# A change to a kernel

A Trainium2 kernel in raw Bass. Each change is traced through the code before it is run; then its result is given, and at the end why.

## The inputs

The reference program's inputs, by name, type and shape:

~~~text
L0_attn_x: float32 [8, 256, 128]
L0_attn_Wq: float32 [128, 128]
L0_attn_bq: float32 [128]
L0_attn_Wk: float32 [128, 128]
L0_attn_bk: float32 [128]
L0_attn_Wv: float32 [128, 128]
L0_attn_bv: float32 [128]
L0_attn_Wo: float32 [128, 128]
L0_attn_bo: float32 [128]
L0_ffn_router_w: float32 [8, 128]
L0_ffn_router_bias: float32 [8]
L0_ffn_sw1: float32 [128, 256]
L0_ffn_sw3: float32 [128, 256]
L0_ffn_sw2: float32 [256, 128]
L0_ffn_ew1: float32 [8, 128, 128]
L0_ffn_ew2: float32 [8, 128, 128]
~~~

## The kernel

This version passes the check below. Parts that the changes do not touch are left out, as marked.

~~~python
from contextlib import ExitStack
import numpy as np
import concourse.bass as bass
from concourse import mybir
F32 = mybir.dt.float32
F32R = mybir.dt.float32r
ALU = mybir.AluOpType
ACT = mybir.ActivationFunctionType
AX = mybir.AxisListType
P = 128
NB, S = 8, 256
H, HD = 16, 8
TOK = NB * S
NTILE = TOK // P
GT = 512
NG = TOK // GT
TPG = GT // P
QT = S // P
NT = 4
HPS = 4
NHALF = NB * NT * QT
NMAX = 3
NE = 8
PIECES = 16
NSH = 2
NSHARED = NG * NSH
SHARED = range(NE, NE + NSHARED)
NWHOLE = NG * (NSH + NE) - 2
NUNITS = NWHOLE + 4
NHB = 4
VW = HD + 1
ROWS = 32
COPIES = ((1, 0, 0), (0, 0, 1))
NC = 4
WARM = 10
SHIFT_D = (0, 4)
NDIRECT = 2 * NT
SCALE = float(np.float32(1.0) / np.sqrt(np.float32(HD)))
EPS = 1e-5
SPLIT = 512 + NE * P
W1, W3, E1, W2, E2, RW = 0, 256, 512, 512 + NE * P, 512 + NE * P + 256, 512 + 2 * NE * P + 256
WCOLS = RW + NE
class Slot:
    def __init__(self, s=None, m=None):
        self.s, self.m, self.pv, self.jobs = s, m, [], []
def lay_out_slots():
# ... lines 47 to 49 left out
    for n, job in ((0, ("first", 0)), (0, ("first", 1)), (0, ("high", 0)), (1, ("first", 2)),
                   (2, ("first", 3)), (2, ("first", 4)), (3, ("first", 5)), (4, ("first", 6)), (5, ("first", 7)), (7, ("k", 1)),
                   (8, ("v", 1)), (8, ("store", (1, 1))), (9, ("q", 1)), (9, ("store", (1, 0))), (10, ("shift", 0)),
                   (10, ("v", 0)), (11, ("k", 2)), (12, ("q", 2)), (12, ("split rw", 0))):
        slots[n].jobs.append(job)
# ... lines 55 to 64 left out
    for p in (NHALF - 2, NHALF - 1):
        at[p + 2].pv.append(p)
    def put(s, *jobs):
        at[s].jobs += jobs
    put(0, ("store", (2, 1)), ("store", (2, 0)), ("load w", 0))
    put(3, ("bo", 0))
    for n in range(NG):
        put(5 + 2 * n, ("add bo", n))
    for n, job in ((0, ("v", 2)), (1, ("v", 3)), (7, ("k", 3)), (8, ("store", (3, 1))), (9, ("q", 3)), (11, ("store", (3, 0)))):
        put(n, job)
    for n in range(PIECES):
        put(15 + n, ("split w", n))
    for b in range(1, NB):
        slot = next(n for n in range(len(slots)) if slots[n].m == 8 * b + 7) + 2
        slots[slot].jobs.insert(0, ("shift", b))
    for slot in slots:
        if slot.m is not None and slot.m % 8 == 7:
            slot.jobs.insert(0, ("tops", slot.m // 8))
    route = (("route0", 1), ("sig", 2), ("route1", 3), ("route2", 4), ("route3", 6), ("rank", 8), ("route4", 9), ("den", 10),
             ("route5", 11))
    for b in range(NB - 1):
        first = 8 * (b + 1)
        for kind, n in (("norm", 2), ("attT", 3), ("wo", 4), ("y", 5), ("yT", 9)):
            put(first + n, (kind, b))
        if b < NB - 2:
            put(first + 14, ("router0", b))
            put(first + 15, ("router", b))
        if b % 2:
            for kind, n in route:
                put(first + 15 + n, (kind, b // 2))
            if b // 2 < 2:
                put(first + 32 - 3 * (b // 2), ("combT", b // 2))
                put(first + 34 - 3 * (b // 2), ("load gates", b // 2))
    for u in range(NUNITS):
        put(NHALF + u, ("unit", u))
        put(NHALF + u + 2, ("down", u))
    for n, job in ((2, ("norm", NB - 1)), (4, ("attT", NB - 1)), (5, ("wo", NB - 1)), (5, ("y", NB - 1)), (8, ("router0", NB - 2)),
                   (8, ("router", NB - 2)), (10, ("yT", NB - 1)), (12, ("router0", NB - 1)), (12, ("router", NB - 1)),
                   (13, ("combT", 2)), (15, ("load gates", 2)), (24, ("combT", 3)), (26, ("load gates", 3))):
        put(NHALF + n, job)
    for kind, n in route:
        put(NHALF + 12 + n, (kind, NG - 1))
    for f in range(len(FIN)):
        s = NHALF + fin_last(f)
        put(s + 3, ("accT", f))
        put(s + (3 if fin_last(f) == NWHOLE + 1 else 4), ("finT", f))
        put(s + (7 if f == NG - 1 else 8), ("norm2", f))
    for slot in slots:
        slot.jobs += [("rstd2", n) for kind, n in slot.jobs if kind == "finT"]
    return slots
def group_of(u):
    if u in SHARED:
        return divmod(u - SHARED.start, NSH)
    e = u if u < NE else u - NSHARED - (2 if u >= NWHOLE + 2 else 0)
    return e // NE, NSH + e % NE
def cols_of(u):
    if u < NWHOLE:
        return slice(0, GT)
    return slice(0, GT // 2) if u < NWHOLE + 2 else slice(GT // 2, GT)
def first_of(g):
    return min(u for u in range(NUNITS) if group_of(u)[0] == g)
def last_of(g):
    return max(u for u in range(NUNITS) if group_of(u)[0] == g)
FIN = [(g, 0, TPG) for g in range(NG - 1)] + [(NG - 1, t, t + TPG // 2) for t in (0, TPG // 2)]
def fin_last(f):
    return last_of(f) if f < NG - 1 else NWHOLE + 1 + 2 * (f - NG + 1)
def build_layer(nc, x, x_t, w_attn, w_first, b_first, b_rows, w_ffn, out):
    ctx = ExitStack()
    with ctx:
        def sb(name, shape, dt=F32):
            return ctx.enter_context(nc.sbuf_tensor(name, shape, dt))
        def sem(name):
            return ctx.enter_context(nc.semaphore(name))
        gate_dram = nc.dram_tensor("gate_scratch", (NG, NE, GT), F32, kind="Internal").ap()
# ... lines 139 to 176 left out
        rsum = sb("rsum", [P, QT * H // 2, 2])
        att = sb("att", [P, QT, P])
# ... lines 179 to 204 left out
        ring = [ctx.enter_context(nc.psum_tensor(f"ring{i}", [P, 512], F32)) for i in range(2)]
        max_bank = [ctx.enter_context(nc.psum_tensor(f"max_bank{i}", [P, 512], F32)) for i in range(NMAX)]
        pv_bank = ctx.enter_context(nc.psum_tensor("pv_bank", [P, 512], F32))
        misc_bank = ctx.enter_context(nc.psum_tensor("misc_bank", [P, 512], F32))
        sum_bank = ctx.enter_context(nc.psum_tensor("sum_bank", [P, 512], F32))
        first_bank = [ring[0], ring[1], pv_bank, sum_bank]
        acc_bank = [sum_bank] + max_bank
        xt_loaded = [sem(f"xt_loaded{n}") for n in range(NG + 1)]
        stack_set = sem("stack_set")
        x_loaded, wa_loaded, brow_loaded, rw_loaded, wf_loaded = (
            sem("x_loaded"), sem("wa_loaded"), sem("brow_loaded"), sem("rw_loaded"), sem("wf_loaded"))
        w1_loaded = [sem(f"w1_loaded{n}") for n in range(3)]
        first_cols_loaded = sem("first_cols_loaded")
        ident_set, earlier_set, v_ones_set = sem("ident_set"), sem("earlier_set"), sem("v_ones_set")
        first_proj, first_read, first_dve, first_pool = sem("first_proj"), sem("first_read"), sem("first_dve"), sem("first_pool")
        qk_hi_made, qk_lo_made = sem("qk_hi_made"), sem("qk_lo_made")
        stack_stored = [[sem(f"stack_stored{u}_{i}") for i in range(2)] for u in range(NG)]
        shift_loaded = [sem(f"shift_loaded{i}") for i in range(2)]
        max_scores, max_taken, top_split = sem("max_scores"), sem("max_taken"), sem("top_split")
        scores_made, probs_made, pv_made, pv_taken = sem("scores_made"), sem("probs_made"), sem("pv_made"), sem("pv_taken")
        misc_made, misc_act, misc_dve = sem("misc_made"), sem("misc_act"), sem("misc_dve")
        dve_chain, pool_chain = sem("dve_chain"), sem("pool_chain")
        xb_made, stats_made, y_made, yt_made = sem("xb_made"), sem("stats_made"), sem("y_made"), sem("yt_made")
        route_dve, route_pool = sem("route_dve"), sem("route_pool")
        gate_stored = sem("gate_stored")
        gates_loaded = [sem(f"gates_loaded{i}") for i in range(2)]
        rw_split, w_hi_made, w_split = sem("rw_split"), sem("w_hi_made"), sem("w_split")
        up_made, act_made, sh_read, hid_dve, down_made = (
            sem("up_made"), sem("act_made"), sem("sh_read"), sem("hid_dve"), sem("down_made"))
        acc_taken, fin_stats, fin_rstd, fin_out = sem("acc_taken"), sem("fin_stats"), sem("fin_rstd"), sem("fin_out")
        out_stored = sem("out_stored")
        slots = lay_out_slots()
        tail = next(n for n, slot in enumerate(slots) if ("unit", 0) in slot.jobs)
        first_s = next(n for n, slot in enumerate(slots) if slot.s == 0)
        TAKER = {"k": "act", "q": "act", "v": "act", "bo": "dve", "shift": "act", "norm": "dve", "attT": "act", "wo": "dve",
                 "yT": "act", "router": "act", "combT": "act", "third": "hid", "finT": "dve"}
        def taker(u):
            return TAKER[u[0]]
        uses, bank_of, before = [], {}, {}
        latest, rotation = {}, 0
        early_bank = {("v", 1): (ring[1], 6), ("v", 0): (pv_bank, 7)}
        for n, slot in enumerate(slots):
            banks = ([misc_bank, sum_bank] if n < first_s else [misc_bank] if n < tail else [misc_bank, max_bank[2]] if n < tail + 3
                     else [misc_bank, pv_bank, max_bank[2]] if n < tail + 14 else [misc_bank, pv_bank])
            for kind, u in slot.jobs:
                use = ("third", u) if kind == "unit" and u in SHARED else (kind, u)
                if use[0] not in TAKER:
                    continue
                uses.append(use)
                if use in early_bank:
                    bank_of[use] = early_bank[use][0]
                    continue
                bank = banks[rotation % len(banks)]
                rotation += 1
                before[use], bank_of[use], latest[bank.name] = latest.get(bank.name), bank, use
        made = {u: sum(w[0] != "third" for w in uses[:i + 1]) for i, u in enumerate(uses)}
        taken = {u: sum(taker(w) == taker(u) for w in uses[:i + 1]) for i, u in enumerate(uses)}
        staged = [u for u in uses if u[0] in ("q", "k")]
        ring_of, ring_before, ring_latest, n_scores, n_units = {}, {}, {}, 0, 0
        for slot in slots:
            for use in ([("scores", 2 * slot.s), ("scores", 2 * slot.s + 1)] if slot.s is not None else []) + [
                    job for job in slot.jobs if job[0] == "unit"]:
                if use[0] == "scores":
                    bank, n_scores = (ring + [sum_bank])[n_scores % 3], n_scores + 1
                else:
                    bank, n_units = ring[n_units % 2], n_units + 1
                ring_of[use], ring_before[use], ring_latest[bank.name] = bank, ring_latest.get(bank.name), use
        def s_heads(s):
            return (0, 1) if s % 2 == 0 else (2, 3)
        def m_heads(m):
            return (2, 3) if m % 2 == 0 else (0, 1)
        def misc_of(u):
            return bank_of[u]
        def acc_parts(g, cols):
            if g < NG - 1:
                return [(acc_bank[g], cols)]
            halves = [(acc_bank[g], slice(0, GT // 2)), (acc_bank[0], slice(GT // 2, GT))]
            return halves if cols == slice(0, GT) else [h for h in halves if h[1] == cols]
        def wait_hid(eng, u):
            eng.wait_ge(hid_dve, u + 1)
        def wait_taken(eng, u):
            if taker(u) == "hid":
                wait_hid(eng, u[1])
            else:
                eng.wait_ge({"act": misc_act, "dve": misc_dve}[taker(u)], taken[u])
        def wait_bank(eng, u):
            if u in early_bank:
                eng.wait_ge(first_read, early_bank[u][1])
            elif before[u] is not None:
                wait_taken(eng, before[u])
            elif bank_of[u] in max_bank:
                eng.wait_ge(max_taken, 2 * NHALF)
            elif bank_of[u] is pv_bank:
                eng.wait_ge(pv_taken, 2 * NB)
            elif bank_of[u] is sum_bank:
                eng.wait_ge(first_read, NDIRECT)
        def wait_stored(eng, u):
            for i in range(2):
                eng.wait_ge(stack_stored[u][i], 16 * len(COPIES[i]) * NT)
        def wait_first(eng, n):
            eng.wait_ge(*((first_dve, 1) if n == 0 else (first_pool, n)))
        def copy_rows(eng, u, i):
            k = staged.index(("qk"[i], u))
            eng.wait_ge(stack_set, 2)
            for c in sorted(range(len(COPIES[i])), key=lambda c: COPIES[i][c]):
                part = COPIES[i][c]
                eng.wait_ge(qk_lo_made if part else qk_hi_made, k + 1)
                for t in range(NT):
                    eng.dma_start(stacks[i][c:P:NC, t, tokens(u)].bitcast(F32),
                                  parts[u % 2][ROWS * t:ROWS * (t + 1), i, part, :].bitcast(F32)).then_inc(
                                      stack_stored[u][i], 16)
        def link(eng, chain, count, ins):
            count[0] += 1
            ins.then_inc(chain, 1)
            eng.wait_ge(chain, count[0])
        def tokens(g):
            return slice(g * GT, (g + 1) * GT)
        def tiles(g):
            return slice(g * TPG, (g + 1) * TPG)
        block = ctx.enter_context(nc.Block())
        @block.sync
        def _(sp):
# ... lines 327 to 329 left out
            for n, cols in enumerate(x_cols):
# ... lines 331 to 335 left out
                if n == 1:
                    sp.dma_start(brow[:, :], b_rows.to_broadcast([P, P + NE])).then_inc(brow_loaded, 16)
            for g in range(NG):
                sp.dma_start(xs[:, tiles(g), :], xg[:, tiles(g), :]).then_inc(x_loaded, 16)
            for slot in slots:
                for kind, n in slot.jobs:
                    if kind == "load w":
                        sp.dma_start(wf[:, :], w_ffn[:, 0:RW]).then_inc(wf_loaded, 16)
                    if kind == "load gates":
# ... lines 345 to 352 left out
                        src = gate_dram.rearrange("(o g) e t -> o g (e t)", o=1)[:, n, :]
                        sp.dma_start(gates_mem[:, n % 2, :], src.to_broadcast([P, NE * GT])).then_inc(gates_loaded[n % 2], 16)
                    if kind == "store" and n != (1, 0):
                        copy_rows(sp, *n)
# ... lines 357 to 366 left out
        def _(pool):
            cnt = [0]
            def chain(ins):
                link(pool, pool_chain, cnt, ins)
            chain(pool.memset(ident[:, :], 0.0))
            pool.affine_select(out=ident[:, :], in_=ident[:, :], compare_op=ALU.not_equal, fill=1.0, base=0,
                               pattern=[[-1, P]], channel_multiplier=1).then_inc(ident_set, 1)
            pool.memset(qstack[:, :, GT:].bitcast(F32), 0.0).then_inc(stack_set, 1)
            pool.memset(v_parts[:, :, 0:3:2, HD:VW], 1.0).then_inc(v_ones_set, 1)
            pool.memset(v_parts[:, :, 1, :], 0.0).then_inc(v_ones_set, 1)
            pool.memset(minus_half[:, :], -0.5)
# ... lines 378 to 382 left out
            for slot in slots:
                for kind, n in slot.jobs:
                    if kind == "tops":
                        pool.wait_ge(max_taken, 16 * (n + 1))
                        if n >= 2:
                            pool.wait_ge(misc_made, made["shift", n - 2])
                        tops = top[:, n % 2, :, :, :].rearrange("p j t q -> p j (t q)")
                        hi, lo = (top_parts[:, n % 2, :, i, :, :].rearrange("p j t q -> p j (t q)") for i in range(2))
# ... lines 391 to 393 left out
                    if kind == "split rw":
                        pool.wait_ge(rw_loaded, 16)
                        chain(pool.tensor_scalar(rw_parts[:, 0, :], rw[:, :], 1.0, None, ALU.mult))
                        pool.tensor_tensor(rw_parts[:, 1, :], rw[:, :], rw_parts[:, 0, :].bitcast(F32),
                                           ALU.subtract).then_inc(rw_split, 1)
                    if kind == "split w":
                        if n == 0:
                            pool.wait_ge(wf_loaded, 16)
                        c = cuts[n]
                        pool.tensor_scalar(wf_hi[:, c], wf[:, c], 1.0, None, ALU.mult).then_inc(w_hi_made, 1)
                        pool.wait_ge(w_hi_made, n + 1)
                        pool.tensor_tensor(wf_lo[:, c], wf[:, c], wf_hi[:, c].bitcast(F32), ALU.subtract).then_inc(w_split, 1)
                    if kind == "first" and n:
                        batch, t = divmod(n, NT)
                        pool.wait_ge(first_read, n + 1)
                        for i in range(2):
                            ins = pool.tensor_tensor(stacks[i][:, t, batch * S:(batch + 1) * S], first_raw[:, n % 2, i, :], first_high[:, n % 2, i, :],
                                                     ALU.subtract)
                        ins.then_inc(first_pool, 1)
                    if kind == "store" and n == (1, 0):
                        copy_rows(pool, *n)
                    if kind in ("q", "k"):
                        i = "qk".index(kind)
                        part = parts[n % 2]
                        wait_taken(pool, (kind, n))
                        if n >= 3:
                            wait_stored(pool, n - 2)
                        pool.tensor_tensor(part[:, i, 1, :], qk[:, i, :], part[:, i, 0, :].bitcast(F32),
                                           ALU.subtract).then_inc(qk_lo_made, 1)
                    if kind == "add bo":
                        if n == 0:
                            wait_taken(pool, ("bo", 0))
                            pool.wait_ge(x_loaded, 16 * NG)
                        pool.tensor_tensor(xs[:, tiles(n), :], xs[:, tiles(n), :],
                                           bo_all[:, None, :].to_broadcast([P, TPG, P]), ALU.add).then_inc(xb_made, 1)
                    if kind == "y":
                        pool.wait_ge(stats_made, n + 1)
                        chain(pool.tensor_scalar(rstd1[:, :], mv1[:, :, 1], EPS, None, ALU.add))
                        chain(pool.tensor_tensor(rstd1[:, :], rstd1[:, :], minus_half[:, 0:QT], ALU.pow))
                        for t in range(QT):
                            ins = pool.tensor_scalar(xs[:, QT * n + t, :], res1[:, t, :], mv1[:, t, 0:1],
                                                     rstd1[:, t:t + 1], ALU.subtract, ALU.mult)
                        ins.then_inc(y_made, 1)
                    if kind == "yT":
                        wait_taken(pool, (kind, n))
                        c = slice(n * S, (n + 1) * S)
                        chain(pool.tensor_scalar(yt_hi[:, c], yt_raw[:, n % 2, :], 1.0, None, ALU.mult))
                        pool.tensor_tensor(yt_lo[:, c], yt_raw[:, n % 2, :], yt_hi[:, c].bitcast(F32), ALU.subtract).then_inc(yt_made, 1)
                    if kind == "rstd2":
                        pool.wait_ge(fin_stats, n + 1)
                        t = slice(*FIN[n][1:])
                        chain(pool.tensor_scalar(rstd2[:, t], mv2[:, t, 1], EPS, None, ALU.add))
                        pool.tensor_tensor(rstd2[:, t], rstd2[:, t], minus_half[:, t], ALU.pow).then_inc(fin_rstd, 1)
                    if kind == "route0":
                        wait_taken(pool, ("router", 2 * n + 1))
                        pool.tensor_scalar(expl[:, :, :], expl[:, :, :], 1.0, None, ALU.add).then_inc(route_pool, 1)
                    if kind == "route1":
                        pool.wait_ge(route_dve, 3 * n + 1)
                        chain(pool.tensor_tensor(sel[:, :, :], sig[:, :, :],
                                                 brow[:, None, P:].to_broadcast([P, TPG, NE]), ALU.add))
                        for t in range(TPG):
                            ins = pool.tensor_tensor(diff[:, t, :, :], sel[:, t, None, :].to_broadcast([P, NE, NE]),
                                                     sel[:, t, :, None].to_broadcast([P, NE, NE]), ALU.subtract)
                        chain(ins)
                    if kind == "route2":
                        if n == 0:
                            pool.wait_ge(earlier_set, 1)
                        pool.tensor_scalar(tie[:, :, :, :], diff[:, :, :, :], 0.0, None, ALU.is_equal)
                        chain(pool.tensor_scalar(diff[:, :, :, :], diff[:, :, :, :], 0.0, None, ALU.is_gt))
                    if kind == "route3":
                        for t in range(TPG):
                            ins = pool.tensor_tensor(tie[:, t, :, :], tie[:, t, :, :], earlier[:, :, :], ALU.mult)
                        chain(ins)
                        pool.tensor_tensor(diff[:, :, :, :], diff[:, :, :, :], tie[:, :, :, :],
                                           ALU.add).then_inc(route_pool, 1)
                    if kind == "route4":
                        pool.wait_ge(route_dve, 3 * n + 2)
                        chain(pool.tensor_scalar(mask[:, :, :], rank[:, :, :], 1.5, None, ALU.is_lt))
                        pool.tensor_tensor(picked[:, :, :], mask[:, :, :], sig[:, :, :], ALU.mult).then_inc(route_pool, 1)
                    if kind == "route5":
                        pool.wait_ge(route_dve, 3 * n + 3)
# ... lines 475 to 481 left out
                        if n:
                            pool.wait_ge(misc_made, made["combT", n - 1])
                        pool.tensor_tensor(comb[:, :, :], picked[:, :, :], mask[:, :, :], ALU.add).then_inc(route_pool, 1)
        @block.scalar
        def _(act):
# ... lines 487 to 494 left out
            for slot in slots:
# ... lines 496 to 506 left out
                for p in slot.pv:
                    if p % 4 == 3:
                        act.wait_ge(pv_made, p + 1)
                        n = p // 4
                        if n >= 4:
                            act.wait_ge(misc_made, made["norm", n // 2 - 2])
                        nc.scalar.copy(att_raw[:, n // 2 % 2, n % 2, :], pv_bank[:, 0:S]).then_inc(pv_taken, 1)
                for kind, b in slot.jobs:
                    if TAKER.get(kind) == "act":
# ... lines 516 to 518 left out
                    if kind == "first":
                        batch, t = divmod(b, NT)
                        bank = first_bank[b % 4]
                        act.wait_ge(first_proj, b + 1)
                        if b == 0:
# ... lines 524 to 526 left out
                        for i in range(2):
                            c = slice(i * NT + t, i * NT + t + 1)
                            if b:
                                nc.scalar.activation(first_raw[:, b % 2, i, :], bank[:, i * S:(i + 1) * S], ACT.Identity,
                                                     bias=b1[:, c])
                            ins = nc.scalar.activation(first_high[:, b % 2, i, :].bitcast(F32R), bank[:, i * S:(i + 1) * S],
                                                       ACT.Identity, bias=b1_low[:, c], scale=low_rows[:, i:i + 1])
                        ins.then_inc(first_read, 1)
                    if kind in ("q", "k"):
# ... lines 536 to 538 left out
                        if b >= 3:
                            wait_stored(act, b - 2)
                        nc.scalar.activation(parts[b % 2][:, i, 0, :], misc[:, :], ACT.Identity,
                                             bias=bqkv[:, i:i + 1]).then_inc(qk_hi_made, 1)
                        if b >= 2:
                            act.wait_ge(qk_lo_made, staged.index((kind, b - 1)) + 1)
                        nc.scalar.activation(qk[:, i, :], misc[:, :], ACT.Identity, bias=bqkv[:, i:i + 1]).then_inc(misc_act, 1)
                    if kind == "v":
                        nc.scalar.copy(v_parts[:, b * TPG * H // 2:(b + 1) * TPG * H // 2, 0:3:2, 0:HD],
                                       misc[:, :].rearrange("p (n k d) -> p n k d", k=2, d=HD)).then_inc(misc_act, 1)
                    if kind == "shift":
                        if b >= 2:
                            act.wait_ge(shift_loaded[b % 2], 16 * (b // 2))
                        nc.scalar.copy(top_rows[:, b % 2, :], misc[0:2 * NT * HPS, 0:S]).then_inc(misc_act, 1)
                        wait_taken(act, (kind, b))
                        r = [NC * d + NC - 1 for d in SHIFT_D]
                        act.dma_start(qstack[r[0]:P:r[1] - r[0], :, b * S:(b + 1) * S].bitcast(F32),
                                      top_rows[:, b % 2, :].bitcast(F32)).then_inc(shift_loaded[b % 2], 16)
                    if kind == "attT":
                        nc.scalar.copy(att_t[:, :], misc[:, 0:S]).then_inc(misc_act, 1)
                    if kind == "yT":
                        if b >= 2:
                            act.wait_ge(yt_made, b - 1)
                        nc.scalar.copy(yt_raw[:, b % 2, :], misc[:, 0:S]).then_inc(misc_act, 1)
                    if kind == "router":
                        if b % 2 == 0 and b:
                            act.wait_ge(route_dve, 3 * (b // 2) - 2)
                        nc.scalar.activation(expl[:, QT * (b % 2):QT * (b % 2) + QT, :],
                                             misc[:, 0:QT * NE].rearrange("p (t e) -> p t e", e=NE), ACT.Exp,
                                             scale=-1.0).then_inc(misc_act, 1)
                    if kind == "combT":
                        if b:
                            act.wait_ge(gate_stored, 16 * b)
                        nc.scalar.copy(comb_t[:, :], misc[0:NE, :]).then_inc(misc_act, 1)
                    if kind == "unit":
                        act.wait_ge(up_made, b + 1)
                        if b >= 2:
                            wait_hid(act, b - 2)
                        bank, c = ring_of[kind, b], cols_of(b)
                        if b in SHARED:
                            nc.scalar.activation(act_out[:, b % 2, :], bank[:, :], ACT.Tanh, scale=0.5).then_inc(act_made, 1)
                        else:
                            nc.scalar.activation(act_out[:, b % 2, c], bank[:, c], ACT.Gelu).then_inc(act_made, 1)
                    if kind == "accT":
                        g, t0, t1 = FIN[b]
                        act.wait_ge(down_made, fin_last(b) + 1)
                        if g and t0 == 0:
                            act.wait_ge(misc_made, made["finT", g - 1])
                        [(bank, c)] = acc_parts(g, slice(t0 * P, t1 * P))
                        nc.scalar.copy(acc_t[:, c], bank[:, c]).then_inc(acc_taken, 1)
        @block.vector
        def _(dve):
            cnt = [0]
            def chain(ins):
                link(dve, dve_chain, cnt, ins)
            dve.memset(kstack[:, :, GT:].bitcast(F32), 1.0).then_inc(stack_set, 1)
            for slot in slots:
# ... lines 596 to 603 left out
                                          max_bank[(2 * m + r) % NMAX][:, :].rearrange("p (h k) -> p h k", h=2),
                                          AX.X, ALU.max).then_inc(max_taken, 1)
                for kind, b in slot.jobs:
                    if kind in TAKER:
                        misc = misc_of((kind, b))
                    if kind == "high":
                        dve.wait_ge(first_read, b + 1)
                        for i in range(2):
                            ins = dve.scalar_tensor_tensor(out=stacks[i][:, b, 0:S], in0=first_bank[b][:, i * S:(i + 1) * S],
                                                           scalar=b1[:, i * NT + b:i * NT + b + 1], in1=first_high[:, b % 2, i, :],
                                                           op0=ALU.add, op1=ALU.subtract)
                        ins.then_inc(first_dve, 1)
                    if kind == "bo":
                        dve.wait_ge(brow_loaded, 16)
                        dve.wait_ge(misc_made, made[kind, b])
                        dve.tensor_tensor(bo_all[:, :], misc[:, 0:P], brow[:, 0:P], ALU.add).then_inc(misc_dve, 1)
                    if kind == "norm":
                        dve.wait_ge(misc_made, made[kind, b])
                        heads = misc[:, :].rearrange("p (n r) -> p n r", r=32)[:, :, 0:2 * VW].rearrange(
                            "p n (k w) -> p n k w", k=2)
                        chain(dve.reciprocal(rsum[:, :, :], heads[:, :, :, HD]))
                        dve.tensor_tensor(att[:, :, :].rearrange("p t (n k d) -> p (t n) k d", k=2, d=HD), heads[:, :, :, 0:HD],
                                          rsum[:, :, :, None].to_broadcast([P, QT * H // 2, 2, HD]),
                                          ALU.mult).then_inc(misc_dve, 1)
                    if kind == "wo":
                        dve.wait_ge(misc_made, made[kind, b])
                        dve.wait_ge(xb_made, b // 2 + 1)
                        if b:
                            dve.wait_ge(y_made, b)
                        dve.tensor_tensor(res1[:, :, :], misc[:, 0:S].rearrange("p (t d) -> p t d", t=QT),
                                          xs[:, QT * b:QT * b + QT, :], ALU.add).then_inc(misc_dve, 1)
                        wait_taken(dve, (kind, b))
                        for t in range(QT):
                            ins = dve.bn_stats(stats1[:, t, :], res1[:, t, :])
                        chain(ins)
                        for t in range(QT):
                            ins = dve.bn_aggr(mv1[:, t, :], stats1[:, t, :])
                        ins.then_inc(stats_made, 1)
                    if kind == "sig":
                        dve.wait_ge(route_pool, 4 * b + 1)
                        dve.reciprocal(sig[:, :, :], expl[:, :, :]).then_inc(route_dve, 1)
                    if kind == "rank":
                        dve.wait_ge(route_pool, 4 * b + 2)
                        dve.tensor_reduce(rank[:, :, :], diff[:, :, :, :], AX.X, ALU.add).then_inc(route_dve, 1)
                    if kind == "den":
                        dve.wait_ge(route_pool, 4 * b + 3)
                        chain(dve.tensor_reduce(den[:, :], picked[:, :, :], AX.X, ALU.add))
                        chain(dve.tensor_scalar(den_inv[:, :], den[:, :], 1e-9, None, ALU.add))
                        dve.reciprocal(den_inv[:, :], den_inv[:, :]).then_inc(route_dve, 1)
                    if kind == "unit":
                        g, n = group_of(b)
# ... lines 655 to 659 left out
                        if n < NSH:
                            dve.scalar_tensor_tensor(out=act_out[:, b % 2, :], in0=act_out[:, b % 2, :], scalar=1.0,
                                                     in1=ring_of[kind, b][:, :], op0=ALU.add, op1=ALU.mult).then_inc(sh_read, 1)
                            dve.wait_ge(sh_read, b - SHARED.start + 1)
                            dve.scalar_tensor_tensor(out=hid[:, b % NHB, :], in0=act_out[:, b % 2, :], scalar=0.5,
                                                     in1=misc_of(("third", b))[:, :], op0=ALU.mult, op1=ALU.mult).then_inc(hid_dve, 1)
                        else:
                            dve.wait_ge(gates_loaded[g % 2], 16 * (g // 2 + 1))
                            e, c = n - NSH, cols_of(b)
                            dve.tensor_tensor(hid[:, b % NHB, c], act_out[:, b % 2, c],
                                              gates_mem[:, g % 2, e * GT + c.start:e * GT + c.stop], ALU.mult).then_inc(hid_dve, 1)
                    if kind == "finT":
                        g, t0, t1 = FIN[b]
# ... lines 673 to 675 left out
                        dve.tensor_tensor(res2[:, t0:t1, :], misc[:, t0 * P:t1 * P].rearrange("p (t d) -> p t d", d=P),
                                          xs[:, g * TPG + t0:g * TPG + t1, :], ALU.add).then_inc(misc_dve, 1)
                        wait_taken(dve, (kind, b))
                        for t in range(t0, t1):
# ... lines 680 to 692 left out
        def _(pe):
            mm = nc.tensor.matmul
            def three(out_ap, w_hi, w_lo, m_hi, m_lo, first, last):
                mm(out_ap, w_lo, m_hi, start=first, stop=False)
                mm(out_ap, w_hi, m_lo, start=False, stop=False)
                return mm(out_ap, w_hi, m_hi, start=False, stop=last)
            def wait_ring(use):
                if ring_before[use] is None:
                    if ring_of[use] is sum_bank:
                        wait_taken(pe, latest[sum_bank.name])
                    return
                kind, n = ring_before[use]
                if kind == "scores":
                    pe.wait_ge(probs_made, n + 1)
                elif n in SHARED:
                    pe.wait_ge(sh_read, n - SHARED.start + 1)
                else:
                    pe.wait_ge(act_made, n + 1)
            def scores(s, r, kt):
                (b, t), j = divmod(s // 2, NT), s_heads(s)[r]
                rows, k = slice(ROWS * j, ROWS * (j + 1)), b * S + kt * P
                ins = mm(ring_of["scores", 2 * s + r][:, kt * S:(kt + 1) * S], kstack[rows, t, k:k + P],
                         qstack[rows, t, b * S:(b + 1) * S], start=True, stop=True)
                if kt == QT - 1:
                    ins.then_inc(scores_made, 1)
            def maxima(m, r, qt):
                (b, t), j = divmod(m // 2, NT), m_heads(m)[r]
                rows, q = slice(ROWS * j, ROWS * (j + 1)), b * S + qt * P
                ins = mm(max_bank[(2 * m + r) % NMAX][:, qt * S:(qt + 1) * S], qstack[rows, t, q:q + P],
                         kstack[rows, t, b * S:(b + 1) * S], start=True, stop=True)
                if qt == QT - 1:
                    ins.then_inc(max_scores, 1)
# ... lines 725 to 742 left out
            for slot in slots:
# ... lines 744 to 768 left out
                for kind, b in slot.jobs:
# ... lines 770 to 773 left out
                    if kind == "router0":
                        wait_bank(pe, ("router", b))
                    if kind == "first":
                        batch, t = divmod(b, NT)
# ... lines 778 to 787 left out
                    if kind in ("q", "k"):
                        if (kind, b) == staged[0]:
                            pe.wait_ge(wa_loaded, 16)
                        if kind == "k":
                            pe.wait_ge(xt_loaded[b + 1], 16)
                        mm(misc[:, :], wa[:, "qk".index(kind), :], xt[:, tokens(b)], start=True, stop=True).then_inc(misc_made, 1)
                    if kind == "v":
                        pe.wait_ge(xt_loaded[b + 1], 16)
                        for t in range(TPG):
                            ins = mm(misc[:, t * P:(t + 1) * P], xt[:, (b * TPG + t) * P:(b * TPG + t + 1) * P], wa[:, 2, :],
                                     start=True, stop=True)
                        ins.then_inc(misc_made, 1)
                    if kind == "bo":
                        mm(misc[:, 0:P], bqkv[:, 2:3].to_broadcast([P, P]), wa[:, 3, :], start=True, stop=True).then_inc(misc_made, 1)
                    if kind == "shift":
                        pe.wait_ge(top_split, b + 1)
                        for t in range(QT):
                            ins = nc.tensor.transpose(
                                misc[0:2 * NT * HPS, t * P:(t + 1) * P],
                                top_parts[:, b % 2, :, :, :, t].rearrange("p j n t -> p (j n t)").bitcast(F32), ident[:, :])
                        ins.then_inc(misc_made, 1)
                    if kind == "norm":
                        pe.wait_ge(pv_taken, 2 * (b + 1))
                        for t in range(QT):
                            for n in range(2):
                                ins = nc.tensor.transpose(misc[:, (2 * t + n) * P:(2 * t + n + 1) * P],
                                                          att_raw[:, b % 2, n, t * P:(t + 1) * P], ident[:, :])
                        ins.then_inc(misc_made, 1)
                    if kind == "attT":
                        wait_taken(pe, ("norm", b))
                        for t in range(QT):
                            ins = nc.tensor.transpose(misc[:, t * P:(t + 1) * P], att[:, t, :], ident[:, :])
                        ins.then_inc(misc_made, 1)
                    if kind == "wo":
                        wait_taken(pe, ("attT", b))
                        for t in range(QT):
                            ins = mm(misc[:, t * P:(t + 1) * P], att_t[:, t * P:(t + 1) * P], wa[:, 3, :],
                                     start=True, stop=True)
                        ins.then_inc(misc_made, 1)
                    if kind == "yT":
                        pe.wait_ge(y_made, b + 1)
                        for t in range(QT):
                            ins = nc.tensor.transpose(misc[:, t * P:(t + 1) * P], xs[:, QT * b + t, :], ident[:, :])
                        ins.then_inc(misc_made, 1)
                    if kind in ("router0", "router"):
                        misc, t = misc_of(("router", b)), int(kind == "router")
                        if kind == "router0":
                            pe.wait_ge(rw_split, 1)
                            pe.wait_ge(yt_made, b + 1)
                        tok = slice((QT * b + t) * P, (QT * b + t + 1) * P)
                        ins = three(misc[:, t * NE:(t + 1) * NE], yt_hi[:, tok], yt_lo[:, tok],
                                    rw_parts[:, 0, :], rw_parts[:, 1, :], True, True)
                        if t:
                            ins.then_inc(misc_made, 1)
                    if kind == "combT":
                        pe.wait_ge(route_pool, 4 * b + 4)
                        for t in range(TPG):
                            ins = nc.tensor.transpose(misc[0:NE, t * P:(t + 1) * P], comb[:, t, :], ident[:, :])
                        ins.then_inc(misc_made, 1)
                    if kind == "unit":
# ... lines 848 to 851 left out
                        wait_ring((kind, b))
                        bank = ring_of[kind, b]
                        if n < NSH:
                            c = slice(W1 + n * P, W1 + (n + 1) * P)
# ... lines 856 to 889 left out
_ARGS = ("x", "x_t", "w_attn", "w_first", "b_first", "b_rows", "w_ffn")
def lay_out(i):
    def by_tile_group_d(w):
        return w.reshape(-1, 2, HPS, 2, HD).transpose(0, 1, 3, 2, 4).reshape(w.shape)
    def stacked(w):
        rows = np.zeros((len(w), NT, HPS, HD, NC), w.dtype)
        rows[..., 0:NC - 1] = by_tile_group_d(w).reshape(len(w), NT, HPS, HD, 1)
        return rows.reshape(len(w), NT, P)
# ... lines 898 to 912 left out
def kernel(**inputs):
    import concourse.bacc as _bacc
    from concourse.bass_utils import run_bass_kernel_spmd as _run
    nc = _bacc.Bacc("TRN2", target_bir_lowering=False, num_devices=1)
    arrays = {f"{n}_dram": np.ascontiguousarray(a) for n, a in lay_out(inputs).items()}
    args = [nc.dram_tensor(n, a.shape, mybir.dt.from_np(a.dtype), kind="ExternalInput").ap() for n, a in arrays.items()]
    args.append(nc.dram_tensor("out_dram", (NB, S, P), F32, kind="ExternalOutput").ap())
    build_layer(nc, *args)
    return _run(nc, [arrays], core_ids=[0]).results[0]["out_dram"]
~~~

## The check

Each version is built for the chip and then run in the instruction-level simulator with its race detector on. The run must end, and the outputs must be finite and agree with the reference within bounds. A version can fail by a data race, a semaphore race, a deadlock, NaN or inf, wrong values, a read of memory that it has not written, or a refusal by the build. The simulator fills memory that was never written with NaN and refuses most reads of bytes that still belong to an earlier tile.

## Change 1, to the kernel above

~~~diff
--- before.py
+++ after.py
@@ -84,17 +84,17 @@
              ("route5", 11))
     for b in range(NB - 1):
         first = 8 * (b + 1)
-        for kind, n in (("norm", 2), ("attT", 3), ("wo", 4), ("y", 5), ("yT", 9)):
+        for kind, n in (("norm", 2), ("attT", 4), ("wo", 6), ("y", 6), ("yT", 11)):
             put(first + n, (kind, b))
         if b < NB - 2:
-            put(first + 14, ("router0", b))
-            put(first + 15, ("router", b))
+            put(first + 15, ("router0", b))
+            put(first + 16, ("router", b))
         if b % 2:
             for kind, n in route:
-                put(first + 15 + n, (kind, b // 2))
+                put(first + 16 + n, (kind, b // 2))
             if b // 2 < 2:
-                put(first + 32 - 3 * (b // 2), ("combT", b // 2))
-                put(first + 34 - 3 * (b // 2), ("load gates", b // 2))
+                put(first + 33 - 4 * (b // 2), ("combT", b // 2))
+                put(first + 35 - 4 * (b // 2), ("load gates", b // 2))
     for u in range(NUNITS):
         put(NHALF + u, ("unit", u))
         put(NHALF + u + 2, ("down", u))
@@ -223,6 +223,7 @@
         max_scores, max_taken, top_split = sem("max_scores"), sem("max_taken"), sem("top_split")
         scores_made, probs_made, pv_made, pv_taken = sem("scores_made"), sem("probs_made"), sem("pv_made"), sem("pv_taken")
         misc_made, misc_act, misc_dve = sem("misc_made"), sem("misc_act"), sem("misc_dve")
+        rsum_made, att_made = sem("rsum_made"), sem("att_made")
         dve_chain, pool_chain = sem("dve_chain"), sem("pool_chain")
         xb_made, stats_made, y_made, yt_made = sem("xb_made"), sem("stats_made"), sem("y_made"), sem("yt_made")
         route_dve, route_pool = sem("route_dve"), sem("route_pool")
@@ -236,7 +237,7 @@
         slots = lay_out_slots()
         tail = next(n for n, slot in enumerate(slots) if ("unit", 0) in slot.jobs)
         first_s = next(n for n, slot in enumerate(slots) if slot.s == 0)
-        TAKER = {"k": "act", "q": "act", "v": "act", "bo": "dve", "shift": "act", "norm": "dve", "attT": "act", "wo": "dve",
+        TAKER = {"k": "act", "q": "act", "v": "act", "bo": "dve", "shift": "act", "norm": "act", "attT": "act", "wo": "dve",
                  "yT": "act", "router": "act", "combT": "act", "third": "hid", "finT": "dve"}
         def taker(u):
             return TAKER[u[0]]
@@ -298,6 +299,10 @@
                 eng.wait_ge(pv_taken, 2 * NB)
             elif bank_of[u] is sum_bank:
                 eng.wait_ge(first_read, NDIRECT)
+        def heads_of(bank):
+            return bank[:, :].rearrange("p (n r) -> p n r", r=32)[:, :, 0:2 * VW].rearrange("p n (k w) -> p n k w", k=2)
+        def by_head(tile):
+            return tile[:, :, :].rearrange("p t (n k d) -> p (t n) k d", k=2, d=HD)
         def wait_stored(eng, u):
             for i in range(2):
                 eng.wait_ge(stack_stored[u][i], 16 * len(COPIES[i]) * NT)
@@ -426,6 +431,10 @@
                             pool.wait_ge(x_loaded, 16 * NG)
                         pool.tensor_tensor(xs[:, tiles(n), :], xs[:, tiles(n), :],
                                            bo_all[:, None, :].to_broadcast([P, TPG, P]), ALU.add).then_inc(xb_made, 1)
+                    if kind == "norm":
+                        wait_taken(pool, (kind, n))
+                        pool.tensor_tensor(by_head(att), by_head(att), rsum[:, :, :, None].to_broadcast([P, QT * H // 2, 2, HD]),
+                                           ALU.mult).then_inc(att_made, 1)
                     if kind == "y":
                         pool.wait_ge(stats_made, n + 1)
                         chain(pool.tensor_scalar(rstd1[:, :], mv1[:, :, 1], EPS, None, ALU.add))
@@ -554,6 +563,9 @@
                         r = [NC * d + NC - 1 for d in SHIFT_D]
                         act.dma_start(qstack[r[0]:P:r[1] - r[0], :, b * S:(b + 1) * S].bitcast(F32),
                                       top_rows[:, b % 2, :].bitcast(F32)).then_inc(shift_loaded[b % 2], 16)
+                    if kind == "norm":
+                        act.wait_ge(rsum_made, b + 1)
+                        nc.scalar.copy(by_head(att), heads_of(misc)[:, :, :, 0:HD]).then_inc(misc_act, 1)
                     if kind == "attT":
                         nc.scalar.copy(att_t[:, :], misc[:, 0:S]).then_inc(misc_act, 1)
                     if kind == "yT":
@@ -619,12 +631,9 @@
                         dve.tensor_tensor(bo_all[:, :], misc[:, 0:P], brow[:, 0:P], ALU.add).then_inc(misc_dve, 1)
                     if kind == "norm":
                         dve.wait_ge(misc_made, made[kind, b])
-                        heads = misc[:, :].rearrange("p (n r) -> p n r", r=32)[:, :, 0:2 * VW].rearrange(
-                            "p n (k w) -> p n k w", k=2)
-                        chain(dve.reciprocal(rsum[:, :, :], heads[:, :, :, HD]))
-                        dve.tensor_tensor(att[:, :, :].rearrange("p t (n k d) -> p (t n) k d", k=2, d=HD), heads[:, :, :, 0:HD],
-                                          rsum[:, :, :, None].to_broadcast([P, QT * H // 2, 2, HD]),
-                                          ALU.mult).then_inc(misc_dve, 1)
+                        if b:
+                            dve.wait_ge(att_made, b)
+                        dve.reciprocal(rsum[:, :, :], heads_of(misc)[:, :, :, HD]).then_inc(rsum_made, 1)
                     if kind == "wo":
                         dve.wait_ge(misc_made, made[kind, b])
                         dve.wait_ge(xb_made, b // 2 + 1)
@@ -814,7 +823,7 @@
                                                           att_raw[:, b % 2, n, t * P:(t + 1) * P], ident[:, :])
                         ins.then_inc(misc_made, 1)
                     if kind == "attT":
-                        wait_taken(pe, ("norm", b))
+                        pe.wait_ge(att_made, b + 1)
                         for t in range(QT):
                             ins = nc.tensor.transpose(misc[:, t * P:(t + 1) * P], att[:, t, :], ident[:, :])
                         ins.then_inc(misc_made, 1)
~~~

### Trace

1. The diff, hunk by hunk.
   - `lay_out_slots`: attT +3→+4, wo +4→+6, y +5→+6, yT +9→+11, router0/router +14/+15→+15/+16. Route base is +15→+16. combT is `33 - 4*(b//2)` and load gates `35 - 4*(b//2)`.
   - New semaphores `rsum_made`, `att_made`.
   - `TAKER["norm"]` goes from dve to act. This alters `taken`, hence every `misc_act` and `misc_dve` threshold.
   - New helpers `heads_of` and `by_head`.
   - Pool: a new in-place multiply on `att` with `rsum`.
   - ACT: a new copy from the PSUM bank to `att`.
   - DVE: the reciprocal alone remains, with `rsum_made`; the multiply, its chain wait and `misc_dve` are gone.
   - PE: attT waits on `att_made` instead of `wait_taken(norm)`.

2. Views. `heads_of` gives [P,16,2,9] with steps 32 and 9, and `[..., 0:HD]` gives [P,16,2,8]. `by_head(att)`: t steps 128 and n steps 16, so `(t n)` merges to 16 entries of step 16. `rsum` is [P,16,2], broadcast over 8. All are 128 × 16 × 2 × 8 and match. ACT reads fp32 PSUM and writes SBUF, which is allowed. Pool touches only `att` and `rsum`, both SBUF, so the rule of the Trainium skill's PSUM page (GpSimd cannot touch PSUM) is kept. The in-place multiply names each element once with identical in and out patterns.

3. The norm chain at b = 0. PE increments `misc_made`. DVE waits for it, skips the `if b:` wait, and writes `rsum` with `.then_inc(rsum_made, 1)`. ACT does `act.wait_ge(rsum_made, b + 1)`, then copies. Can DVE and ACT read the bank together? No: ACT starts after the reciprocal completes. Pool does `wait_taken(pool, (kind, n))` on `misc_act`. Does Pool see `rsum`? It has no direct wait, but the ACT increment follows a wait on `rsum_made`, so the write is ordered transitively. PE waits `att_made` ≥ 1 and transposes.

4. Reuse at b = 1, and b = 7.
   - `rsum`: DVE waits `att_made` ≥ 1, the completed Pool read of batch 0. At b = 7 it waits 7.
   - `att`: ACT overwrites it after `rsum_made` ≥ 2, which follows `misc_made` of norm 1. PE issues norm 1 after attT 0, and matmuls complete in program order by the Trainium skill's TensorE page. The transposes of attT 0 have therefore finished reading. The Pool write of batch 0 is covered by `att_made`.

5. Does the removed chain wait expose anything? It ordered reciprocal before multiply on DVE. The multiply has moved, and the next DVE work does not read `rsum`. DVE's `link` count is local and stays consistent.

6. Counts. `taken` counts uses of one taker in `uses` order. ACT increments `misc_act` once per act use in the same slot order: k, q, v, shift, norm, attT, yT, router, combT. DVE increments `misc_dve` for bo, wo, finT, which matches norm's removal. Even without it `rsum_made` implies the bank was made. The next user of norm's bank waits on `misc_act`, and that implies the DVE read too.

7. New slots, s numbered. Batch 0, first = 8: norm 10, attT 12, wo and y 14, yT 19, router0 23, router 24. Batch 3, first = 32: norm 34, attT 36, wo 38, yT 43, router0 47, router 48. Batch 6, first = 56: norm 58, attT 60, wo 62, yT 67. Each producer precedes its consumer. In the wo slot DVE does wo and Pool does y from `stats_made`; DVE wo waits only `y_made` ≥ b, the previous batch.

8. Router halves. `router0` calls `wait_bank(pe, ("router", b))` and writes the bank, while the bank's place in `uses` is at `router`. Can another use fall between residues 7 and 0 modulo 8? norm is at 2, yT at 3, attT at 4, wo at 6. combT falls at 49 and 61, not 48. k, q, v and bo end by s = 11, before 23. Shifts go to index 0 of the slot two after m = 8b+7. The m placement is left out, so their residue cannot be read off. A shift at residue 0 would have to come a whole batch early or alongside its own scores; the old and new layouts both leave residue 5 unused. This remains the unseen part.

9. Router 5 crosses into the tail: router0 at s = 63, router at 64, which is the slot of `("unit", 0)`. Its bank now comes from `[misc_bank, max_bank[2]]`. Printed uses before it: 6 of q/k, 2 of v, bo, 8 shifts, 21 norm/attT/wo, 6 yT, 5 routers, 2 combT, 51 in all. 51 % 2 = 1 gives `max_bank[2]`, with `before` None. Is that bank free? `wait_bank` requires `max_taken` ≥ 128, every maximum reduced, and maxima lead the scores. If unseen jobs made the count even, `misc_bank` with its previous taker is waited for instead. Router is put before unit 0 in slot 64, and units' third banks start only at unit 8, s = 72.

10. The tail afterwards. norm 7 takes 52 % 2 = 0, `misc_bank`. yT 6 at s = 67 takes 53 % 3 = 2, `max_bank[2]`, waiting for router 5's `misc_act`. attT 7 takes 54 % 3 = 0 and waits for norm 7 on `misc_act`. wo 7 takes `pv_bank`, waiting `pv_taken` ≥ 16, with the last copy in slot 65. From attT 7 on the rotation is as before. Group 3 accumulates in `max_bank[2]` from down 14 at s = 80; its wait is left out, but the last sharers before s = 78 keep their places.

11. Routing. Group 0: router 1 at 32, route0 33, sig 34, route5 43, combT 49, load 51. Group 1: 48, 49, 50, 59, 61, 63. Group 2: 64, 65, 66, 75, then combT at 77. Group 3: router 7 at 76, route0 77. No two groups overlap on Pool, so `4 * n` counts hold. `expl` reuse: router 2 at 40 waits `route_dve` ≥ 1 (sig at 34), router 4 at 56 waits 4 (sig at 50), router 6 at 72 waits 7 (sig at 66). `comb` reuse: route5 at 59 waits for combT 0 at 49, and at 75 for combT 1 at 61.

12. Other moved buffers. yT 5 at 59 precedes router0 5 at 63. yT 6 at 67 precedes router0 6 at 72. `att_t` is rewritten by attT b+1 at 8b+20, after wo b at 8b+14 and through `misc_made`. `yt_raw` keeps its `yt_made` wait. `res1` and `mv1` keep `y_made`.

13. Deadlock. In slot 66 the jobs are unit 2, down 0, norm 7. ACT finishes Gelu of unit 2 before blocking on `rsum_made` ≥ 8; DVE's product of unit 2 needs that Gelu, then it reaches the reciprocal. PE reaches norm after down 0, which of the units needs unit 0 only. In a middle slot such as 34 the chain PE→DVE→ACT→Pool stays inside the slot, and no printed wait points to a later slot.

14. Weighing. No printed line gives an unordered access, a wrong count or a cycle. The riskiest new access is ACT's overwrite of `att`, closed by `act.wait_ge(rsum_made, b + 1)` behind DVE's `misc_made` wait. The second is router 5's early write of `max_bank[2]`, closed by `eng.wait_ge(max_taken, 2 * NHALF)`. What remains is the unseen shift placement and group 3's first wait. The forecast is a pass.

Verdict before the run: it passes the check (chance of passing: 88 in 100).

### Result

The version passed the check. It also gave the right result on a Trainium2 chip.

## Why change 1 passed

A near version deadlocked:

~~~text
DeadlockException: Deadlock detected!
simulate(): machine quiescent with 18 timeline(s) still parked — deadlock:
  core 0 I-1067: parked on SemWait { wait: SyncWait { sync_type: semaphore, id: 137, ant_name: Some("scores_made"), wait_mode: sem_ge_imm, wait_value: Some(97), wait_reg: None }, receive_overhead_ns: 8 }
  core 0 I-146: parked on SemWait { wait: SyncWait { sync_type: semaphore, id: 142, ant_name: Some("misc_act"), wait_mode: sem_ge_imm, wait_value: Some(35), wait_reg: None }, receive_overhead_ns: 0 }
[cut]
~~~

From that version to this one:

~~~diff
--- before.py
+++ after.py
@@ -94,6 +94,6 @@
                 put(first + 16 + n, (kind, b // 2))
             if b // 2 < 2:
-                put(first + 32 - 3 * (b // 2), ("combT", b // 2))
-                put(first + 34 - 3 * (b // 2), ("load gates", b // 2))
+                put(first + 33 - 4 * (b // 2), ("combT", b // 2))
+                put(first + 35 - 4 * (b // 2), ("load gates", b // 2))
     for u in range(NUNITS):
         put(NHALF + u, ("unit", u))
~~~

The easiest break lies between `router0` and `router`. `router0` calls `wait_bank(pe, ("router", b))`, but `before` is filled when the later `router` job is reached. From `first_s` up to the tail `banks` holds only `misc_bank`, so a bank use placed between the two becomes a predecessor that PE has not yet issued.

Change 1 puts `router0` of batch 3 at s = 47 and its `router` at 48. The near version's `first + 32 - 3 * (b // 2)` gives 48 for b = 1, and that `put` runs before batch 3's. `("combT", 0)` then precedes `("router", 3)` in `uses`. PE would wait at 47 for a copy whose transpose it issues only at 48. `put(first + 33 - 4 * (b // 2), ("combT", b // 2))` gives 49, after `router`; for b = 3 both formulas give 61.

The message fits. `scores_made` 97 is the first score of s = 48, never made. `misc_act` 35 is likely combT 0: 28 printed ACT uses up to it plus seven shifts, whose placement is left out. The message does not name the engines. The rule, that a queue cannot wait for what it issues later itself, follows from the code.

The trace in hindsight. Step 8 decided it: "combT falls at 49 and 61, not 48" closes the fault that the near version shows. Five details are false.
- Step 1, "hence every `misc_act` and `misc_dve` threshold": `taken` is a running count, so the thresholds of uses before norm 0, such as bo and the q, k and v uses, do not change.
- Step 7, "waits only `y_made` ≥ b": DVE's `wo` also waits on `misc_made` and `xb_made`.
- Step 8, "both leave residue 5 unused": combT 1 stands at 61, residue 5, in both layouts.
- Step 9, "2 of v": four are printed. Two are early and do not advance the rotation, so 53 uses give its 51.
- Step 13, "unit 2, down 0, norm 7": the printed puts give sig 2, down 0, unit 2, norm 7, so sig 2 is missing and down 0 precedes unit 2.

Steps 6, 8, 9 and 10 leaned on left-out lines. The passes settle that shift placement and group 3's first wait cause no failure in this version.

To carry over. When jobs move in a slot schedule where an early half waits for the bank predecessor of its later half, list every bank use between the two slots, including the `put` order inside the later slot.
